# A change to a kernel

A Trainium2 kernel in raw Bass. Each change is traced through the code before it is run; then its result is given, and at the end why.

## The inputs

From the reference program:

~~~python
kernel_name = 'mk_dlrm_tower_d1_rec_r8_d4c152'
~~~

The reference program's inputs, by name, type and shape:

~~~text
dense_ctx: float32 [2048, 16]
ids: int32 [2048, 39]
tbl_0: float32 [1000, 32]
tbl_1: float32 [12500, 32]
tbl_2: float32 [1250, 32]
tbl_3: float32 [1250, 32]
tbl_4: float32 [1000, 32]
tbl_5: float32 [12500, 32]
tbl_6: float32 [1250, 32]
tbl_7: float32 [125000, 32]
tbl_8: float32 [1000, 32]
tbl_9: float32 [1000, 32]
tbl_10: float32 [125000, 32]
tbl_11: float32 [12500, 32]
tbl_12: float32 [125000, 32]
tbl_13: float32 [1250, 32]
tbl_14: float32 [125000, 32]
tbl_15: float32 [1250, 32]
tbl_16: float32 [1000, 32]
tbl_17: float32 [125000, 32]
tbl_18: float32 [1000, 32]
tbl_19: float32 [12500, 32]
tbl_20: float32 [1000, 32]
tbl_21: float32 [1250, 32]
tbl_22: float32 [12500, 32]
tbl_23: float32 [1250, 32]
tbl_24: float32 [1250, 32]
tbl_25: float32 [1250, 32]
tbl_26: float32 [125000, 32]
tbl_27: float32 [1250, 32]
tbl_28: float32 [1250, 32]
tbl_29: float32 [125000, 32]
tbl_30: float32 [1000, 32]
tbl_31: float32 [1000, 32]
tbl_32: float32 [1250, 32]
tbl_33: float32 [12500, 32]
tbl_34: float32 [1250, 32]
tbl_35: float32 [1000, 32]
tbl_36: float32 [1000, 32]
tbl_37: float32 [1000, 32]
tbl_38: float32 [1000, 32]
W_top1: float32 [208, 512]
b_top1: float32 [512]
W_top2: float32 [512, 256]
b_top2: float32 [256]
W_top3: float32 [256, 1]
L0_rec_W1: float32 [1521, 128]
L0_rec_W2: float32 [2496, 128]
~~~

## The kernel

This version passes the check below.

~~~python
from contextlib import ExitStack
import concourse.bass as bass
from concourse import mybir
F32 = mybir.dt.float32
BF16 = mybir.dt.bfloat16
I32 = mybir.dt.int32
ALU = mybir.AluOpType
ACT = mybir.ActivationFunctionType
FIELDS = 39
DIM = 32
BATCH = 2048
TILE = 128
GROUPS = 4
BLOCKS = TILE // GROUPS
ROUNDS = BATCH // (2 * TILE)
QUARTERS = 4
QCOLS = TILE * DIM // QUARTERS
QBLOCKS = BLOCKS // QUARTERS
HALF = QCOLS // 2
HID = 64
FIN2 = 128
COPIES = 3
ROWS = COPIES * FIELDS
SHIFTS = (FIELDS + 1) // 2
CHUNKS = -(-SHIFTS // COPIES)
LAST_ROWS = (SHIFTS - COPIES * (CHUNKS - 1)) * FIELDS
HALF_F = (FIELDS + 1) // 2
PADDED = 2 * HALF_F
GCOLS = 2 * GROUPS * HALF_F
GRAM_BATCHES = (3, 3, 2)
SELECTED = 3
TOP1, TOP2, CTX = 512, 256, 16
M1, M2 = TOP1 // 128, TOP2 // 128
PAIR = 2 * TILE
USES = SELECTED + 1
ORDER = (0, 1, 3, 2, 4, 5, 6)
BANK = {0: 0, 1: 1, 2: 0, "left": 1}
SELECT_AT = {False: {0: (2, 0), 1: ("left", 1), 3: (0, 1), 4: (1, 1)},
             True: {0: (2, 0), 4: ("left", 1), 5: (0, 1), 6: (1, 1)}}
LEFT_AT = {False: 2, True: 4}
PREPARE = {False: {"turn": (0, 0), "high": (0, 2), "rest": (0, 5), "mid": (0, 6), "low": (1, 3),
                   "cols": {(2, 0): (0,), (2, 1): (1,), (3, 0): (2,), (3, 1): (3,)}},
           True: {"turn": (2, 6), "high": (3, 0), "rest": (3, 0), "mid": (3, 1), "low": (3, 1),
                  "cols": {(3, 4): (0,), (3, 5): (1,), (3, 6): (2, 3)}}}
GRAM_AT = (4, 5, 6)
SPREAD_AT = {False: {0: (0, 1), 1: (2, 3), 2: (4,)}, True: {0: (0, 1, 2, 3, 4)}}
AUX_ROUND = 2 * (QUARTERS + QUARTERS * (1 + len(GRAM_BATCHES))) + 6
AUX_END = 1 + len(GRAM_BATCHES) + 6
Y_COPY = 2 * (1 + len(GRAM_BATCHES)) + 6
Y_LAST = AUX_END - QUARTERS
class Count:
    def __init__(self, start, n=0):
        self.start, self.n = start, n
    def next(self):
        self.n += 1
        return self.n
    def value(self, n=None):
        return self.start + (self.n if n is None else n)
def aux_start(i):
    return i * AUX_ROUND - (AUX_END - QUARTERS)
def product_rows(chunk):
    return LAST_ROWS if chunk == CHUNKS - 1 else ROWS
def is_shifted(chunk):
    return chunk >= SELECTED
def dlrm_tower(nc, dense_t, ids, tables, w1_pairs, w1_mirrored, w1_final, w2_pairs,
               w_top1, b_top1, w_top2, b_top2, w_top3, selection, ident, y):
    ctx = ExitStack()
    with ctx:
        def sb(name, shape, dt=F32):
            return ctx.enter_context(nc.sbuf_tensor(name, shape, dt))
        def pb(name, shape, dt=F32):
            return ctx.enter_context(nc.psum_tensor(name, shape, dt))
        def sem(name):
            return ctx.enter_context(nc.semaphore(name))
        w_pair = sb("w_pair", [ROWS, CHUNKS, HID])
        w_final = sb("w_final", [128, HALF_F, HID])
        w_second = sb("w_second", [128, HALF_F, FIN2])
        wt1_z1 = sb("wt1_z1", [128, TOP1])
        wt1_z2 = sb("wt1_z2", [128, TOP1])
        wt1_ctx = sb("wt1_ctx", [CTX, TOP1])
        wt2 = sb("wt2", [128, M1, TOP2])
        wt3 = sb("wt3", [128, M2])
        bias1 = sb("bias1", [128, M1])
        bias2 = sb("bias2", [128, M2])
        select = sb("select", [ROWS, 1 + CHUNKS, 128], BF16)
        eye_bf = sb("eye_bf", [128, 128], BF16)
        eye_f = sb("eye_f", [128, 128])
        ids_sb = [sb(f"ids_sb{p}", [TILE, FIELDS], I32) for p in range(2)]
        x_rows = [sb(f"x_rows{p}", [TILE, FIELDS * DIM]) for p in range(2)]
        x_gd = [sb(f"x_gd{p}", [128, PADDED, BLOCKS]) for p in range(2)]
        x_rest = sb("x_rest", [128, BLOCKS, FIELDS])
        x_parts = sb("x_parts", [128, BLOCKS, COPIES, FIELDS], BF16)
        x_cols = [sb(f"x_cols{p}", [ROWS, QUARTERS, QCOLS], BF16) for p in range(2)]
        left = [sb(f"left{q}", [ROWS, QCOLS]) for q in range(2)]
        product = [sb(f"product{c}", [ROWS, QCOLS]) for c in range(CHUNKS)]
        select_f = product[CHUNKS - 2][:].rearrange("r (c n) -> r c n", n=128)
        w_mirror = product[CHUNKS - 1][:, 0:CHUNKS * HID].rearrange("r (c k) -> r c k", k=HID)
        hidden = [sb(f"hidden{q}", [128, HALF]) for q in range(2)]
        hx = sb("hx", [128, BLOCKS, 2 * HID])
        x_diag = sb("x_diag", [128, BLOCKS, 2, GROUPS, HALF_F])
        gram_h = sb("gram_h", [128, HALF_F, PAIR])
        gram_x = sb("gram_x", [128, HALF_F, PAIR])
        z1 = sb("z1", [128, PAIR])
        z2 = sb("z2", [128, PAIR])
        ctx_t = sb("ctx_t", [CTX, PAIR])
        top1 = sb("top1", [128, M1, PAIR])
        top2 = sb("top2", [128, M2, PAIR])
        y_sb = sb("y_sb", [1, PAIR])
        selected_ps = [pb(f"selected_ps{s}", [128, QCOLS]) for s in range(2)]
        hidden_ps = [pb(f"hidden_ps{q}", [128, HALF]) for q in range(2)]
        aux_ps = [pb(f"aux_ps{n}", [128, HALF]) for n in range(2)]
        gathers_begun = sem("gathers_begun")
        consts = sem("consts_loaded")
        cast = sem("constants_cast")
        ids_loaded = [sem(f"ids_loaded{p}") for p in range(2)]
        gathered = [sem(f"gathered{p}") for p in range(2)]
        ctx_loaded = sem("ctx_loaded")
        cleared = sem("buffers_cleared")
        weights_ready = sem("pair_weights_summed")
        x_turned = sem("x_turned")
        high_ready = sem("high_part_ready")
        rest_ready = sem("rest_ready")
        mid_ready = sem("mid_part_ready")
        parts_ready = sem("x_parts_ready")
        spread = sem("x_spread")
        selected = sem("selected")
        left_copied = sem("left_copied")
        shifted = {c: sem(f"chunk{c}_shifted") for c in range(CHUNKS) if is_shifted(c)}
        products = sem("products_ready")
        summed = sem("products_summed")
        hidden_copied = sem("hidden_copied")
        aux_ready = sem("aux_ready")
        aux_copied = sem("aux_copied")
        y_free = sem("y_free")
        y_stored = sem("y_stored")
        CONSTS = [
            (w_pair[:], w1_pairs), (w_mirror, w1_mirrored), (eye_f[:], ident), (select_f, selection),
            (w_final[:], w1_final), (w_second[:], w2_pairs),
            (wt1_z1[0:HID, :], w_top1[0:HID, :]), (wt1_z1[HID:2 * HID, :], w_top1[0:HID, :]),
            (wt1_z2[:], w_top1[HID:HID + FIN2, :]), (wt1_ctx[:], w_top1[HID + FIN2:, :]),
            (wt2[:], w_top2.rearrange("(m p) n -> p m n", p=128)),
            (wt3[:], w_top3), (bias1[:], b_top1), (bias2[:], b_top2),
        ]
        block = ctx.enter_context(nc.Block())
        @block.sync
        def _(sp):
            def load_ids(i, p):
                sp.dma_start(ids_sb[p][:], ids[bass.ds((2 * i + p) * TILE, TILE), :])\
                  .then_inc(ids_loaded[p], 16)
            def load_ctx(i):
                sp.dma_start(ctx_t[:], dense_t[:, bass.ds(i * PAIR, PAIR)]).then_inc(ctx_loaded, 16)
            def store_y(i):
                last = isinstance(i, int) and i == ROUNDS
                sp.wait_ge(aux_copied, aux_start(i) + (Y_LAST if last else Y_COPY))
                sp.dma_start(y[:, bass.ds((i - 1) * PAIR, PAIR)], y_sb[:]).then_inc(y_stored, 16)
                sp.wait_ge(y_stored, 16 * i)
                sp.sem_inc(y_free, 1)
            def next_ids(i):
                for p in range(2):
                    sp.wait_ge(gathered[p], 16 * FIELDS * i)
                    load_ids(i, p)
            def shift_right_factors(n_quarter, left_q):
                for c in shifted:
                    step = ORDER.index(c)
                    if c == SELECTED:
                        sp.wait_ge(left_copied, n_quarter + 1)
                    if isinstance(n_quarter, int) and n_quarter == 0:
                        sp.wait_ge(weights_ready, 1)
                        sp.wait_ge(cast, 2)
                    else:
                        sp.wait_ge(summed, CHUNKS * n_quarter - CHUNKS + step + 1)
                    copies = product_rows(c) // FIELDS
                    for a in range(copies):
                        shift = COPIES * c + a
                        sp.dma_start(product[c][a * FIELDS:(a + 1) * FIELDS, :],
                                     left[left_q][shift:shift + FIELDS, :]).then_inc(shifted[c], 16)
            def round_(i, first=False, last=False):
                for n in range(2 * QUARTERS):
                    if n == 0 and not last:
                        next_ids(i + 1)
                    if n == 2 and not first:
                        store_y(i)
                        load_ctx(i)
                    if not (last and n == 2 * QUARTERS - 1):
                        shift_right_factors(2 * QUARTERS * i + n + 1, (n + 1) % 2)
            for p in range(2):
                load_ids(0, p)
            for dst, src in CONSTS:
                sp.dma_start(dst, src).then_inc(consts, 16)
            load_ctx(0)
            shift_right_factors(0, 0)
            round_(0, first=True)
            with sp.Fori(1, ROUNDS - 1) as i:
                round_(i)
            round_(ROUNDS - 1, last=True)
            store_y(ROUNDS)
        @block.gpsimd
        def _(pool):
            def gather(i, p, first):
                if not first:
                    pool.wait_ge(x_turned, 2 * i + p - 1)
                pool.wait_ge(ids_loaded[p], 16 * (i + 1))
                pool.sem_inc(gathers_begun, 1)
                for f in range(FIELDS):
                    pool.indirect_dma_start(
                        out=x_rows[p][:, f * DIM:(f + 1) * DIM], out_offset=None,
                        in_=tables[f], in_offset=bass.IndirectOffsetOnAxis(ap=ids_sb[p][:, f:f + 1], axis=0),
                    ).then_inc(gathered[p], 16)
            for p in range(2):
                gather(0, p, True)
            with pool.Fori(1, ROUNDS) as i:
                for p in range(2):
                    gather(i, p, False)
        @block.vector
        def _(dve):
            def turn(i, p):
                dve.wait_ge(gathered[p], 16 * FIELDS * (i + 1))
                nc.vector.transpose(x_gd[p][:, 0:FIELDS, :].rearrange("p f l -> p (f l)"),
                                    x_rows[p][:]).then_inc(x_turned, 1)
            def rest(t, p):
                dve.wait_ge(high_ready, t + 1)
                nc.vector.tensor_tensor(x_rest[:], x_gd[p][:, 0:FIELDS, :].rearrange("p f l -> p l f"),
                                        x_parts[:, :, 0, :], ALU.subtract).then_inc(rest_ready, 1)
            def low(t):
                dve.wait_ge(mid_ready, t + 1)
                nc.vector.tensor_tensor(x_parts[:, :, 2, :], x_rest[:], x_parts[:, :, 1, :],
                                        ALU.subtract).then_inc(parts_ready, 1)
            def round_(i, first=False, last=False):
                quarter = Count(2 * QUARTERS * i)
                prod = Count(2 * QUARTERS * CHUNKS * i)
                for p in range(2):
                    more = not (last and p == 1)
                    first_tile = first and p == 0
                    i_next, p_next = (i, 1) if p == 0 else (i + 1, 0)
                    t_next = 2 * i + p + 1
                    plan = PREPARE[first_tile]
                    for q in range(QUARTERS):
                        for step, c in enumerate(ORDER):
                            rows = product_rows(c)
                            if step == 0:
                                dve.wait_ge(left_copied, quarter.value() + 1)
                            if is_shifted(c):
                                dve.wait_ge(shifted[c], (quarter.value() + 1) * (16 * rows // FIELDS))
                                right = product[c][0:rows, :]
                            else:
                                dve.wait_ge(selected, quarter.value() * USES + c + 2)
                                if not (first_tile and q == 0):
                                    dve.wait_ge(summed, prod.value() + 1 - CHUNKS)
                                right = selected_ps[c % 2][0:rows, :]
                            prod.next()
                            nc.vector.tensor_tensor(product[c][0:rows, :], left[q % 2][0:rows, :],
                                                    right, ALU.mult).then_inc(products, 1)
                            if more and (q, step) == plan["turn"]:
                                if not first_tile:
                                    dve.wait_ge(spread, t_next - 1)
                                turn(i_next, p_next)
                            if more and (q, step) == plan["rest"]:
                                rest(t_next, p_next)
                            if more and (q, step) == plan["low"]:
                                low(t_next)
                        quarter.next()
            for p in range(2):
                nc.vector.memset(x_gd[p][:, FIELDS:PADDED, :], 0.0).then_inc(cleared, 1)
            nc.vector.memset(hx[:, :, HID + FIELDS:2 * HID], 0.0).then_inc(cleared, 1)
            nc.vector.memset(x_diag[:].rearrange("p l a g f -> p (l a g f)"), 0.0).then_inc(cleared, 1)
            nc.vector.memset(y_sb[:], 0.0).then_inc(y_free, 1)
            dve.wait_ge(consts, 16 * len(CONSTS))
            nc.vector.tensor_tensor(w_pair[:], w_pair[:], w_mirror, ALU.add).then_inc(weights_ready, 1)
            turn(0, 0)
            rest(0, 0)
            low(0)
            round_(0, first=True)
            with dve.Fori(1, ROUNDS - 1) as i:
                round_(i)
            round_(ROUNDS - 1, last=True)
        @block.scalar
        def _(act):
            def copy(out, in_):
                return nc.scalar.activation(out, in_, ACT.Copy)
            def high(t, p):
                act.wait_ge(x_turned, t + 1)
                copy(x_parts[:, :, 0, :], x_gd[p][:, 0:FIELDS, :].rearrange("p f l -> p l f"))\
                    .then_inc(high_ready, 1)
            def mid(t):
                act.wait_ge(rest_ready, t + 1)
                copy(x_parts[:, :, 1, :], x_rest[:]).then_inc(mid_ready, 1)
            def spread_x(p, part):
                if part == 0:
                    copy(hx[:, :, HID:HID + FIELDS], x_gd[p][:, 0:FIELDS, :].rearrange("p f l -> p l f"))
                    return
                rows = slice(DIM * (part - 1), DIM * part)
                last = copy(x_diag[rows, :, :, part - 1, :],
                            x_gd[p][rows, :, :].rearrange("p (f a) l -> p l a f", a=2))
                if part == GROUPS:
                    last.then_inc(spread, 1)
            def take_left(n_quarter, q):
                act.wait_ge(selected, n_quarter * USES + 1)
                copy(left[q % 2][:], selected_ps[1][0:ROWS, :]).then_inc(left_copied, 1)
            def take_hidden(n_summed, q):
                act.wait_ge(summed, n_summed)
                copy(hidden[q % 2][:], hidden_ps[q % 2][:]).then_inc(hidden_copied, 1)
            def aux(counts, work):
                n = counts.next()
                act.wait_ge(aux_ready, counts.value())
                work(aux_ps[(n - 1) % 2]).then_inc(aux_copied, 1)
            def x_turn(counts, p, q):
                aux(counts, lambda bank: copy(x_cols[p][:, q, :], bank[:].bitcast(BF16)[0:ROWS, :]))
            def hidden_turn(counts, q):
                out = hx[:, q * QBLOCKS:(q + 1) * QBLOCKS, 0:HID].rearrange("p (c m) k -> p m c k", c=2)
                aux(counts, lambda bank: copy(out, bank[:].rearrange("p (m c k) -> p m c k", c=2, k=HID)))
            def grams(counts, p, q, b):
                n = GRAM_BATCHES[b]
                l0 = q * QBLOCKS + sum(GRAM_BATCHES[:b])
                def work(bank):
                    view = bank[:, 0:n * GCOLS].rearrange("p (l a g f) -> p a l g f", a=2, g=GROUPS, f=HALF_F)
                    for to, rows in ((gram_h, 0), (gram_x, HID)):
                        cols = to[:, :, TILE * p:TILE * (p + 1)].rearrange("p f (g l) -> p l g f", g=GROUPS)
                        for a in range(2):
                            last = copy(cols[HID * a:HID * (a + 1), l0:l0 + n, :, :],
                                        view[rows:rows + HID, a, :, :, :])
                    return last
                aux(counts, work)
            def round_end(counts, what, i):
                def relu(out, bank, m0, bias, ms):
                    for k in range(ms):
                        last = nc.scalar.activation(out[:, m0 + k, :], bank[:, k * PAIR:(k + 1) * PAIR],
                                                    ACT.Relu, bias=bias[:, m0 + k:m0 + k + 1])
                    return last
                if what == "z":
                    aux(counts, lambda bank: copy(z2[:], bank[:, 0:PAIR]))
                    aux(counts, lambda bank: copy(z1[:], bank[:, 0:PAIR]))
                elif what == "top1":
                    aux(counts, lambda bank: relu(top1, bank, 0, bias1, 2))
                    aux(counts, lambda bank: relu(top1, bank, 2, bias1, 2))
                elif what == "top2":
                    aux(counts, lambda bank: relu(top2, bank, 0, bias2, 2))
                else:
                    act.wait_ge(y_free, i)
                    aux(counts, lambda bank: copy(y_sb[:], bank[0:1, 0:PAIR]))
            def quarter_end(counts, p, q):
                hidden_turn(counts, q)
                for b in range(len(GRAM_BATCHES)):
                    grams(counts, p, q, b)
            def round_(i, first=False, last=False):
                quarter = Count(2 * QUARTERS * i)
                aux_n = Count(QUARTERS if first else aux_start(i))
                for p in range(2):
                    more = not (last and p == 1)
                    p_next = 1 - p
                    t = 2 * i + p
                    plan = PREPARE[first and p == 0]
                    for q in range(QUARTERS):
                        before = (p, q - 1) if q else (1 - p, QUARTERS - 1)
                        has_before = not (first and (p, q) == (0, 0))
                        end_of_round = not first and (p, q) == (0, 1)
                        for step in range(CHUNKS):
                            if step == 0 and has_before:
                                take_hidden(quarter.value() * CHUNKS, before[1])
                            if q == 1:
                                for part in SPREAD_AT[end_of_round].get(step, ()):
                                    spread_x(p, part)
                            if step == 0 and end_of_round:
                                round_end(aux_n, "z", i)
                            if more and (q, step) in plan["cols"]:
                                for turned_q in plan["cols"][q, step]:
                                    x_turn(aux_n, p_next, turned_q)
                            if step == LEFT_AT[first and (p, q) == (0, QUARTERS - 1)] \
                                    and (more or q < QUARTERS - 1):
                                take_left(quarter.value() + 1, q + 1)
                            if step == 2 and has_before:
                                hidden_turn(aux_n, before[1])
                            if step == 2 and end_of_round:
                                round_end(aux_n, "top1", i)
                            if more and (q, step) == plan["high"]:
                                high(t + 1, p_next)
                            if has_before and step in GRAM_AT:
                                grams(aux_n, *before, GRAM_AT.index(step))
                            if end_of_round and step == 5:
                                round_end(aux_n, "top2", i)
                            if end_of_round and step == 6:
                                round_end(aux_n, "y", i)
                            if more and (q, step) == plan["mid"]:
                                mid(t + 1)
                        quarter.next()
                return aux_n
            act.wait_ge(cleared, 4)
            act.wait_ge(consts, 16 * len(CONSTS))
            copy(select[:], select_f).then_inc(cast, 1)
            copy(eye_bf[:], eye_f[:]).then_inc(cast, 1)
            high(0, 0)
            mid(0)
            aux_n = Count(0)
            for q in range(QUARTERS):
                x_turn(aux_n, 0, q)
                if q == 0:
                    take_left(0, 0)
            round_(0, first=True)
            with act.Fori(1, ROUNDS - 1) as i:
                round_(i)
            aux_n = round_(ROUNDS - 1, last=True)
            take_hidden(2 * QUARTERS * CHUNKS * ROUNDS, QUARTERS - 1)
            quarter_end(aux_n, 1, QUARTERS - 1)
            for step in ("z", "top1", "top2", "y"):
                round_end(aux_n, step, ROUNDS)
        @block.tensor
        def _(pe):
            def aux(counts, work, needs=None):
                n = counts.next()
                least = n - 2 if needs is None else max(n - 2, needs)
                if not isinstance(counts.start, int) or counts.start + least > 0:
                    pe.wait_ge(aux_copied, counts.value(least))
                work(aux_ps[(n - 1) % 2]).then_inc(aux_ready, 1)
                return n
            def x_turn(counts, t, p, q):
                if q == 0:
                    pe.wait_ge(parts_ready, t + 1)
                def work(bank):
                    for m in range(QBLOCKS):
                        last = nc.tensor.transpose(
                            bank[:].bitcast(BF16)[0:ROWS, m * 128:(m + 1) * 128],
                            x_parts[:, q * QBLOCKS + m, :, :].rearrange("p c f -> p (c f)"), eye_bf[:])
                    return last
                aux(counts, work)
            def hidden_turn(counts, n_copied, q):
                pe.wait_ge(hidden_copied, n_copied)
                def work(bank):
                    for m in range(HALF // 128):
                        cols = slice(m * 128, (m + 1) * 128)
                        last = nc.tensor.transpose(bank[:, cols], hidden[q % 2][:, cols], eye_f[:])
                    return last
                return aux(counts, work)
            def grams(counts, turned, n_spread, q, b):
                if b == 0:
                    pe.wait_ge(spread, n_spread)
                l0 = q * QBLOCKS + sum(GRAM_BATCHES[:b])
                def work(bank):
                    for m in range(GRAM_BATCHES[b]):
                        last = nc.tensor.matmul(
                            bank[:, m * GCOLS:(m + 1) * GCOLS], hx[:, l0 + m, :],
                            x_diag[:, l0 + m, :, :, :].rearrange("p a g f -> p (a g f)"),
                            start=True, stop=True)
                    return last
                return aux(counts, work, turned)
            def z_step(counts, needs):
                def second(bank):
                    for f in range(HALF_F):
                        last = nc.tensor.matmul(bank[:, 0:PAIR], w_second[:, f, :], gram_h[:, f, :],
                                                start=f == 0, stop=f == HALF_F - 1)
                    return last
                def first_(bank):
                    for f in range(HALF_F):
                        half = f % 2
                        last = nc.tensor.matmul(bank[HID * half:HID * (half + 1), 0:PAIR],
                                                w_final[:, f, :], gram_x[:, f, :],
                                                start=f < 2, stop=f >= HALF_F - 2)
                    return last
                aux(counts, second, needs)
                return aux(counts, first_, needs)
            def top1_step(counts, needs, i):
                pe.wait_ge(ctx_loaded, 16 * i)
                for h in range(2):
                    def work(bank):
                        for k in range(2):
                            cols = slice((2 * h + k) * 128, (2 * h + k + 1) * 128)
                            out = bank[:, k * PAIR:(k + 1) * PAIR]
                            nc.tensor.matmul(out, wt1_z1[:, cols], z1[:], start=True, stop=False)
                            nc.tensor.matmul(out, wt1_z2[:, cols], z2[:], start=False, stop=False)
                            last = nc.tensor.matmul(out, wt1_ctx[:, cols], ctx_t[:], start=False, stop=True)
                        return last
                    n = aux(counts, work, needs)
                return n
            def top2_step(counts, needs):
                def work(bank):
                    for k in range(M2):
                        out = bank[:, k * PAIR:(k + 1) * PAIR]
                        for m in range(M1):
                            last = nc.tensor.matmul(out, wt2[:, m, k * 128:(k + 1) * 128], top1[:, m, :],
                                                    start=m == 0, stop=m == M1 - 1)
                    return last
                return aux(counts, work, needs)
            def y_step(counts, needs):
                def work(bank):
                    for m in range(M2):
                        last = nc.tensor.matmul(bank[0:1, 0:PAIR], wt3[:, m:m + 1], top2[:, m, :],
                                                start=m == 0, stop=m == M2 - 1)
                    return last
                aux(counts, work, needs)
            def select_into(bank, what, p, q):
                chunk = 0 if what == "left" else 1 + what
                for h in range(2):
                    last = nc.tensor.matmul(selected_ps[bank][:, h * HALF:(h + 1) * HALF],
                                            select[:, chunk, :], x_cols[p][:, q, h * HALF:(h + 1) * HALF],
                                            start=True, stop=True)
                last.then_inc(selected, 1)
            def sum_products(chunk, q):
                rows = product_rows(chunk)
                for c in range(2):
                    last = nc.tensor.matmul(hidden_ps[q % 2][HID * c:HID * (c + 1), :],
                                            w_pair[0:rows, chunk, :],
                                            product[chunk][0:rows, c * HALF:(c + 1) * HALF],
                                            start=chunk == ORDER[0], stop=chunk == ORDER[-1])
                last.then_inc(summed, 1)
            def round_(i, first=False, last=False):
                quarter = Count(2 * QUARTERS * i)
                prod = Count(2 * QUARTERS * CHUNKS * i)
                aux_n = Count(QUARTERS if first else aux_start(i))
                for p in range(2):
                    more = not (last and p == 1)
                    t = 2 * i + p
                    plan = PREPARE[first and p == 0]
                    for q in range(QUARTERS):
                        before = (p, q - 1) if q else (1 - p, QUARTERS - 1)
                        has_before = not (first and (p, q) == (0, 0))
                        end_of_round = not first and (p, q) == (0, 1)
                        select_at = SELECT_AT[first and (p, q) == (0, QUARTERS - 1)]
                        for step, c in enumerate(ORDER):
                            prod.next()
                            if more and (q, step) in plan["cols"]:
                                for turned_q in plan["cols"][q, step]:
                                    x_turn(aux_n, t + 1, 1 - p, turned_q)
                                    if turned_q == 0:
                                        turned_0 = aux_n.n
                            if step in select_at:
                                what, ahead = select_at[step]
                                if more or q + ahead < QUARTERS:
                                    if (what, ahead) == (1, 1):
                                        pe.wait_ge(left_copied, quarter.value() + 2)
                                    else:
                                        pe.wait_ge(products, prod.value())
                                    if what == "left" and q == QUARTERS - 1:
                                        pe.wait_ge(aux_copied, aux_n.value(turned_0))
                                    select_into(BANK[what], what, (p + (q + ahead) // QUARTERS) % 2,
                                                (q + ahead) % QUARTERS)
                            pe.wait_ge(products, prod.value())
                            if step == 0 and (not first or p or q >= 2):
                                pe.wait_ge(hidden_copied, quarter.value() - 1)
                            sum_products(c, q)
                            if step == 0 and end_of_round:
                                z_n = z_step(aux_n, gram_n)
                            if step == 2 and has_before:
                                turned_n = hidden_turn(aux_n, quarter.value(), before[1])
                            if step == 2 and end_of_round:
                                top_n = top1_step(aux_n, z_n, i)
                            if has_before and step in GRAM_AT:
                                gram_n = grams(aux_n, turned_n, t + 1 if q else t, before[1], GRAM_AT.index(step))
                            if end_of_round and step == 5:
                                top_n = top2_step(aux_n, top_n)
                            if end_of_round and step == 6:
                                y_step(aux_n, top_n)
                        quarter.next()
                return aux_n
            pe.wait_ge(consts, 16 * len(CONSTS))
            pe.wait_ge(cast, 2)
            pe.wait_ge(cleared, 4)
            pe.wait_ge(weights_ready, 1)
            aux_n = Count(0)
            for q in range(QUARTERS):
                x_turn(aux_n, 0, 0, q)
                if q == 0:
                    pe.wait_ge(aux_copied, 1)
                    select_into(BANK["left"], "left", 0, 0)
                    select_into(BANK[0], 0, 0, 0)
            pe.wait_ge(aux_copied, QUARTERS)
            pe.wait_ge(left_copied, 1)
            select_into(BANK[1], 1, 0, 0)
            round_(0, first=True)
            with pe.Fori(1, ROUNDS - 1) as i:
                round_(i)
            aux_n = round_(ROUNDS - 1, last=True)
            turned_n = hidden_turn(aux_n, 2 * QUARTERS * ROUNDS, QUARTERS - 1)
            for b in range(len(GRAM_BATCHES)):
                gram_n = grams(aux_n, turned_n, 2 * ROUNDS, QUARTERS - 1, b)
            z_n = z_step(aux_n, gram_n)
            top_n = top1_step(aux_n, z_n, ROUNDS)
            top_n = top2_step(aux_n, top_n)
            y_step(aux_n, top_n)
def build(nc, a, out):
    dlrm_tower(nc, a["dense_t"], a["ids"], [a[f"tbl_{f}"] for f in range(FIELDS)], a["w1_pairs"],
               a["w1_mirrored"], a["w1_final"], a["w2_pairs"], a["w_top1"], a["b_top1"], a["w_top2"],
               a["b_top2"], a["w_top3"], a["selection"], a["ident"], out)
def lay_out(inputs):
    import numpy as np
    w1 = np.asarray(inputs["L0_rec_W1"]).reshape(FIELDS, FIELDS, 2 * HID)
    w2 = np.asarray(inputs["L0_rec_W2"]).reshape(FIELDS, HID, FIN2)
    i = np.arange(FIELDS)
    pairs = np.zeros((COPIES, FIELDS, CHUNKS, HID), np.float32)
    mirrored = np.zeros((COPIES, FIELDS, CHUNKS, HID), np.float32)
    selection = np.zeros((COPIES, FIELDS, 1 + CHUNKS, 128), np.float32)
    for a in range(COPIES):
        selection[:, i, 0, a * FIELDS + i] = 1.0
        for c in range(CHUNKS):
            shift = COPIES * c + a
            if shift >= SHIFTS:
                continue
            j = (i + shift) % FIELDS
            pairs[a, :, c] = w1[i, j, :HID]
            if shift:
                mirrored[a, :, c] = w1[j, i, :HID]
            selection[:, j, 1 + c, a * FIELDS + i] = 1.0
    final = np.zeros((HALF_F, 2, HID, HID), np.float32)
    second = np.zeros((HALF_F, 2, HID, FIN2), np.float32)
    for f in range(FIELDS):
        final[f // 2, f % 2, :FIELDS] = w1[:, f, HID:]
        second[f // 2, f % 2] = w2[f]
    arrays = {
        "dense_t": np.asarray(inputs["dense_ctx"]).T,
        "ids": np.asarray(inputs["ids"]),
        "w1_pairs": pairs.reshape(ROWS, CHUNKS, HID),
        "w1_mirrored": mirrored.reshape(ROWS, CHUNKS, HID),
        "w1_final": final.transpose(1, 2, 0, 3).reshape(128, HALF_F, HID),
        "w2_pairs": second.transpose(1, 2, 0, 3).reshape(128, HALF_F, FIN2),
        "w_top1": np.asarray(inputs["W_top1"]),
        "b_top1": np.asarray(inputs["b_top1"]).reshape(M1, 128).T,
        "w_top2": np.asarray(inputs["W_top2"]),
        "b_top2": np.asarray(inputs["b_top2"]).reshape(M2, 128).T,
        "w_top3": np.asarray(inputs["W_top3"]).reshape(M2, 128).T,
        "selection": selection.reshape(ROWS, 1 + CHUNKS, 128),
        "ident": np.eye(128, dtype=np.float32),
    }
    for f in range(FIELDS):
        arrays[f"tbl_{f}"] = np.asarray(inputs[f"tbl_{f}"])
    return {k: np.ascontiguousarray(v) for k, v in arrays.items()}
def kernel(**inputs):
    import concourse.bacc as bacc
    from concourse.bass_utils import run_bass_kernel_spmd
    arrays = lay_out(inputs)
    nc = bacc.Bacc("TRN2", target_bir_lowering=False, num_devices=1)
    args = {}
    for name, v in arrays.items():
        args[name] = nc.dram_tensor(f"in_{name}", v.shape, mybir.dt.from_np(v.dtype), kind="ExternalInput").ap()
    out = nc.dram_tensor("y_out", (1, BATCH), F32, kind="ExternalOutput").ap()
    build(nc, args, out)
    r = run_bass_kernel_spmd(nc, [{f"in_{k}": v for k, v in arrays.items()}], core_ids=[0])
    return r.results[0]["y_out"].reshape(BATCH, 1)
~~~

## The check

Each version is built for the chip and then run in the instruction-level simulator with its race detector on. The run must end, and the outputs must be finite and agree with the reference within bounds. A version can fail by a data race, a semaphore race, a deadlock, NaN or inf, wrong values, a read of memory that it has not written, or a refusal by the build. The simulator fills memory that was never written with NaN and refuses most reads of bytes that still belong to an earlier tile. The race detector takes semaphore waits and drains, with what follows from them, as order. Queue order serves between TensorE's matmuls and transposes, except in the row-tile case below; on another engine it does not order a compute instruction's write after an earlier compute instruction's read, whatever the distance. It also counts as data races, when nothing orders them, two engines on one PSUM bank and 32-partition quadrant, reads included; two matmuls from different row tiles of one tiling mode into one bank and quadrant; and two Pool instructions in which different Q7 cores both read or both write the same 16 partitions, the cores being counted from each operand's start partition. A wait on an engine's compute instruction covers its earlier compute instructions. Most reads of SBUF or PSUM bytes last written under another tensor's name are refused, padding included.

## Change 1, to the kernel above

~~~diff
--- before.py
+++ after.py
@@ -35,13 +35,13 @@
 USES = SELECTED + 1
 ORDER = (0, 1, 3, 2, 4, 5, 6)
 BANK = {0: 0, 1: 1, 2: 0, "left": 1}
-SELECT_AT = {False: {0: (2, 0), 1: ("left", 1), 3: (0, 1), 4: (1, 1)},
-             True: {0: (2, 0), 4: ("left", 1), 5: (0, 1), 6: (1, 1)}}
-LEFT_AT = {False: 2, True: 4}
-PREPARE = {False: {"turn": (0, 0), "high": (0, 2), "rest": (0, 5), "mid": (0, 6), "low": (1, 3),
-                   "cols": {(2, 0): (0,), (2, 1): (1,), (3, 0): (2,), (3, 1): (3,)}},
-           True: {"turn": (2, 6), "high": (3, 0), "rest": (3, 0), "mid": (3, 1), "low": (3, 1),
-                  "cols": {(3, 4): (0,), (3, 5): (1,), (3, 6): (2, 3)}}}
+SELECT_AT = {0: (2, 0), 1: ("left", 1), 3: (0, 1), 4: (1, 1)}
+LEFT_AT = 1
+PREPARE = {"turn": (0, 0), "high": (0, 2), "rest": (0, 5), "mid": (0, 6), "low": (1, 3)}
+COLS_AT = {(2, 0): 0, (2, 1): 1, (3, 0): 2, (3, 1): 3}
+ALL = slice(0, BLOCKS)
+AHEAD, OTHERS = slice(0, QBLOCKS), slice(QBLOCKS, BLOCKS)
+STARTED = 2
 GRAM_AT = (4, 5, 6)
 SPREAD_AT = {False: {0: (0, 1), 1: (2, 3), 2: (4,)}, True: {0: (0, 1, 2, 3, 4)}}
 AUX_ROUND = 2 * (QUARTERS + QUARTERS * (1 + len(GRAM_BATCHES))) + 6
@@ -217,23 +217,27 @@
                 dve.wait_ge(gathered[p], 16 * FIELDS * (i + 1))
                 nc.vector.transpose(x_gd[p][:, 0:FIELDS, :].rearrange("p f l -> p (f l)"),
                                     x_rows[p][:]).then_inc(x_turned, 1)
-            def rest(t, p):
-                dve.wait_ge(high_ready, t + 1)
-                nc.vector.tensor_tensor(x_rest[:], x_gd[p][:, 0:FIELDS, :].rearrange("p f l -> p l f"),
-                                        x_parts[:, :, 0, :], ALU.subtract).then_inc(rest_ready, 1)
-            def low(t):
-                dve.wait_ge(mid_ready, t + 1)
-                nc.vector.tensor_tensor(x_parts[:, :, 2, :], x_rest[:], x_parts[:, :, 1, :],
-                                        ALU.subtract).then_inc(parts_ready, 1)
+            def rest(n, p, blocks=ALL):
+                dve.wait_ge(high_ready, n)
+                nc.vector.tensor_tensor(x_rest[:, blocks, :],
+                                        x_gd[p][:, 0:FIELDS, blocks].rearrange("p f l -> p l f"),
+                                        x_parts[:, blocks, 0, :], ALU.subtract).then_inc(rest_ready, 1)
+            def low(n, blocks=ALL):
+                dve.wait_ge(mid_ready, n)
+                nc.vector.tensor_tensor(x_parts[:, blocks, 2, :], x_rest[:, blocks, :],
+                                        x_parts[:, blocks, 1, :], ALU.subtract).then_inc(parts_ready, 1)
+            def start(t):
+                turn(0, t)
+                for n, blocks in enumerate((AHEAD, OTHERS)):
+                    rest(2 * t + n + 1, t, blocks)
+                    low(2 * t + n + 1, blocks)
             def round_(i, first=False, last=False):
                 quarter = Count(2 * QUARTERS * i)
                 prod = Count(2 * QUARTERS * CHUNKS * i)
                 for p in range(2):
-                    more = not (last and p == 1)
-                    first_tile = first and p == 0
+                    more = not (last and p == 1 or first and p == 0)
                     i_next, p_next = (i, 1) if p == 0 else (i + 1, 0)
                     t_next = 2 * i + p + 1
-                    plan = PREPARE[first_tile]
                     for q in range(QUARTERS):
                         for step, c in enumerate(ORDER):
                             rows = product_rows(c)
@@ -244,21 +248,22 @@
                                 right = product[c][0:rows, :]
                             else:
                                 dve.wait_ge(selected, quarter.value() * USES + c + 2)
-                                if not (first_tile and q == 0):
+                                if not (first and (p, q) == (0, 0)):
                                     dve.wait_ge(summed, prod.value() + 1 - CHUNKS)
                                 right = selected_ps[c % 2][0:rows, :]
                             prod.next()
                             nc.vector.tensor_tensor(product[c][0:rows, :], left[q % 2][0:rows, :],
                                                     right, ALU.mult).then_inc(products, 1)
-                            if more and (q, step) == plan["turn"]:
-                                if not first_tile:
-                                    dve.wait_ge(spread, t_next - 1)
+                            if more and (q, step) == PREPARE["turn"]:
+                                dve.wait_ge(spread, t_next - 1)
                                 turn(i_next, p_next)
-                            if more and (q, step) == plan["rest"]:
-                                rest(t_next, p_next)
-                            if more and (q, step) == plan["low"]:
-                                low(t_next)
+                            if more and (q, step) == PREPARE["rest"]:
+                                rest(t_next + 1 + STARTED, p_next)
+                            if more and (q, step) == PREPARE["low"]:
+                                low(t_next + 1 + STARTED)
                         quarter.next()
+                    if first and p == 0:
+                        start(1)
             for p in range(2):
                 nc.vector.memset(x_gd[p][:, FIELDS:PADDED, :], 0.0).then_inc(cleared, 1)
             nc.vector.memset(hx[:, :, HID + FIELDS:2 * HID], 0.0).then_inc(cleared, 1)
@@ -266,9 +271,7 @@
             nc.vector.memset(y_sb[:], 0.0).then_inc(y_free, 1)
             dve.wait_ge(consts, 16 * len(CONSTS))
             nc.vector.tensor_tensor(w_pair[:], w_pair[:], w_mirror, ALU.add).then_inc(weights_ready, 1)
-            turn(0, 0)
-            rest(0, 0)
-            low(0)
+            start(0)
             round_(0, first=True)
             with dve.Fori(1, ROUNDS - 1) as i:
                 round_(i)
@@ -277,13 +280,13 @@
         def _(act):
             def copy(out, in_):
                 return nc.scalar.activation(out, in_, ACT.Copy)
-            def high(t, p):
+            def high(t, p, blocks=ALL):
                 act.wait_ge(x_turned, t + 1)
-                copy(x_parts[:, :, 0, :], x_gd[p][:, 0:FIELDS, :].rearrange("p f l -> p l f"))\
+                copy(x_parts[:, blocks, 0, :], x_gd[p][:, 0:FIELDS, blocks].rearrange("p f l -> p l f"))\
                     .then_inc(high_ready, 1)
-            def mid(t):
-                act.wait_ge(rest_ready, t + 1)
-                copy(x_parts[:, :, 1, :], x_rest[:]).then_inc(mid_ready, 1)
+            def mid(n, blocks=ALL):
+                act.wait_ge(rest_ready, n)
+                copy(x_parts[:, blocks, 1, :], x_rest[:, blocks, :]).then_inc(mid_ready, 1)
             def spread_x(p, part):
                 if part == 0:
                     copy(hx[:, :, HID:HID + FIELDS], x_gd[p][:, 0:FIELDS, :].rearrange("p f l -> p l f"))
@@ -341,14 +344,22 @@
                 hidden_turn(counts, q)
                 for b in range(len(GRAM_BATCHES)):
                     grams(counts, p, q, b)
+            def start(counts, t):
+                for blocks in (AHEAD, OTHERS):
+                    high(t, t, blocks)
+                for n, blocks in enumerate((AHEAD, OTHERS)):
+                    mid(2 * t + n + 1, blocks)
+                for q in range(QUARTERS):
+                    x_turn(counts, t, q)
+                    if q == 0:
+                        take_left(QUARTERS * t, 0)
             def round_(i, first=False, last=False):
                 quarter = Count(2 * QUARTERS * i)
                 aux_n = Count(QUARTERS if first else aux_start(i))
                 for p in range(2):
-                    more = not (last and p == 1)
+                    more = not (last and p == 1 or first and p == 0)
                     p_next = 1 - p
                     t = 2 * i + p
-                    plan = PREPARE[first and p == 0]
                     for q in range(QUARTERS):
                         before = (p, q - 1) if q else (1 - p, QUARTERS - 1)
                         has_before = not (first and (p, q) == (0, 0))
@@ -356,22 +367,20 @@
                         for step in range(CHUNKS):
                             if step == 0 and has_before:
                                 take_hidden(quarter.value() * CHUNKS, before[1])
+                            if step == LEFT_AT and (more or q < QUARTERS - 1):
+                                take_left(quarter.value() + 1, q + 1)
                             if q == 1:
                                 for part in SPREAD_AT[end_of_round].get(step, ()):
                                     spread_x(p, part)
                             if step == 0 and end_of_round:
                                 round_end(aux_n, "z", i)
-                            if more and (q, step) in plan["cols"]:
-                                for turned_q in plan["cols"][q, step]:
-                                    x_turn(aux_n, p_next, turned_q)
-                            if step == LEFT_AT[first and (p, q) == (0, QUARTERS - 1)] \
-                                    and (more or q < QUARTERS - 1):
-                                take_left(quarter.value() + 1, q + 1)
+                            if more and (q, step) in COLS_AT:
+                                x_turn(aux_n, p_next, COLS_AT[q, step])
                             if step == 2 and has_before:
                                 hidden_turn(aux_n, before[1])
                             if step == 2 and end_of_round:
                                 round_end(aux_n, "top1", i)
-                            if more and (q, step) == plan["high"]:
+                            if more and (q, step) == PREPARE["high"]:
                                 high(t + 1, p_next)
                             if has_before and step in GRAM_AT:
                                 grams(aux_n, *before, GRAM_AT.index(step))
@@ -379,21 +388,17 @@
                                 round_end(aux_n, "top2", i)
                             if end_of_round and step == 6:
                                 round_end(aux_n, "y", i)
-                            if more and (q, step) == plan["mid"]:
-                                mid(t + 1)
+                            if more and (q, step) == PREPARE["mid"]:
+                                mid(t + 2 + STARTED)
                         quarter.next()
+                    if first and p == 0:
+                        start(aux_n, 1)
                 return aux_n
             act.wait_ge(cleared, 4)
             act.wait_ge(consts, 16 * len(CONSTS))
             copy(select[:], select_f).then_inc(cast, 1)
             copy(eye_bf[:], eye_f[:]).then_inc(cast, 1)
-            high(0, 0)
-            mid(0)
-            aux_n = Count(0)
-            for q in range(QUARTERS):
-                x_turn(aux_n, 0, q)
-                if q == 0:
-                    take_left(0, 0)
+            start(Count(0), 0)
             round_(0, first=True)
             with act.Fori(1, ROUNDS - 1) as i:
                 round_(i)
@@ -411,9 +416,9 @@
                     pe.wait_ge(aux_copied, counts.value(least))
                 work(aux_ps[(n - 1) % 2]).then_inc(aux_ready, 1)
                 return n
-            def x_turn(counts, t, p, q):
-                if q == 0:
-                    pe.wait_ge(parts_ready, t + 1)
+            def x_turn(counts, q, n_ready=None):
+                if n_ready is not None:
+                    pe.wait_ge(parts_ready, n_ready)
                 def work(bank):
                     for m in range(QBLOCKS):
                         last = nc.tensor.transpose(
@@ -500,28 +505,41 @@
                                             product[chunk][0:rows, c * HALF:(c + 1) * HALF],
                                             start=chunk == ORDER[0], stop=chunk == ORDER[-1])
                 last.then_inc(summed, 1)
+            def start(counts, t):
+                for q in range(QUARTERS):
+                    if q < 2:
+                        x_turn(counts, q, 2 * t + q + 1)
+                    else:
+                        x_turn(counts, q)
+                    if q == 0:
+                        pe.wait_ge(aux_copied, counts.value())
+                        if t:
+                            pe.wait_ge(products, QUARTERS * CHUNKS)
+                        select_into(BANK["left"], "left", t, 0)
+                        select_into(BANK[0], 0, t, 0)
+                pe.wait_ge(aux_copied, counts.value())
+                pe.wait_ge(left_copied, QUARTERS * t + 1)
+                select_into(BANK[1], 1, t, 0)
             def round_(i, first=False, last=False):
                 quarter = Count(2 * QUARTERS * i)
                 prod = Count(2 * QUARTERS * CHUNKS * i)
                 aux_n = Count(QUARTERS if first else aux_start(i))
                 for p in range(2):
-                    more = not (last and p == 1)
+                    more = not (last and p == 1 or first and p == 0)
                     t = 2 * i + p
-                    plan = PREPARE[first and p == 0]
                     for q in range(QUARTERS):
                         before = (p, q - 1) if q else (1 - p, QUARTERS - 1)
                         has_before = not (first and (p, q) == (0, 0))
                         end_of_round = not first and (p, q) == (0, 1)
-                        select_at = SELECT_AT[first and (p, q) == (0, QUARTERS - 1)]
                         for step, c in enumerate(ORDER):
                             prod.next()
-                            if more and (q, step) in plan["cols"]:
-                                for turned_q in plan["cols"][q, step]:
-                                    x_turn(aux_n, t + 1, 1 - p, turned_q)
-                                    if turned_q == 0:
-                                        turned_0 = aux_n.n
-                            if step in select_at:
-                                what, ahead = select_at[step]
+                            if more and (q, step) in COLS_AT:
+                                turned_q = COLS_AT[q, step]
+                                x_turn(aux_n, turned_q, None if turned_q else t + 2 + STARTED)
+                                if turned_q == 0:
+                                    turned_0 = aux_n.n
+                            if step in SELECT_AT:
+                                what, ahead = SELECT_AT[step]
                                 if more or q + ahead < QUARTERS:
                                     if (what, ahead) == (1, 1):
                                         pe.wait_ge(left_copied, quarter.value() + 2)
@@ -548,21 +566,14 @@
                             if end_of_round and step == 6:
                                 y_step(aux_n, top_n)
                         quarter.next()
+                    if first and p == 0:
+                        start(aux_n, 1)
                 return aux_n
             pe.wait_ge(consts, 16 * len(CONSTS))
             pe.wait_ge(cast, 2)
             pe.wait_ge(cleared, 4)
             pe.wait_ge(weights_ready, 1)
-            aux_n = Count(0)
-            for q in range(QUARTERS):
-                x_turn(aux_n, 0, 0, q)
-                if q == 0:
-                    pe.wait_ge(aux_copied, 1)
-                    select_into(BANK["left"], "left", 0, 0)
-                    select_into(BANK[0], 0, 0, 0)
-            pe.wait_ge(aux_copied, QUARTERS)
-            pe.wait_ge(left_copied, 1)
-            select_into(BANK[1], 1, 0, 0)
+            start(Count(0), 0)
             round_(0, first=True)
             with pe.Fori(1, ROUNDS - 1) as i:
                 round_(i)
~~~

### Trace

1. Hunks in order.
- Constants: `SELECT_AT` and `LEFT_AT` lose the first-tile variant; `LEFT_AT` becomes 1 (was 2); `PREPARE` is flat; `COLS_AT`, `AHEAD` (blocks 0-7), `OTHERS` (8-31) and `STARTED = 2` are new.
- Vector: `rest`/`low` take absolute counts and block slices; `start(t)` runs before round 0 and after tile 0; `more` is false for tile 0.
- Scalar: `high`/`mid` sliced; new `start`; `take_left` moves to step 1, before the spread copies.
- Tensor: `x_turn(counts, q, n_ready)`, new `start`, flat plans.
- Semaphores touched, among others: `high_ready`, `rest_ready`, `mid_ready`, `parts_ready`, `left_copied`, `selected`, `products`, `aux_*`, `spread`.

2. Part counts. Tiles 0 and 1 each give two increments: `rest_ready` 1,2 then 3,4. Tile t≥2 should reach t+3. Vector at tile t_next=2i+p+1 waits `t_next + 1 + STARTED` = t_next+3, which is 5 at t_next=2. Before it, `high` totals 4, so 5 needs tile 2's `high`. `mid(t + 2 + STARTED)` with t_next=t+1 is t_next+3. `x_turn` uses `t + 2 + STARTED`, the same. Last tile 15: 18 = 4+14. Counts agree.

3. `start(0)` cross-engine order. Vector: turn, rest A (high≥1), low A (mid≥1), rest B (high≥2), low B (mid≥2). Scalar: high A, high B, mid A (rest≥1), mid B (rest≥2). Vector's low A needs mid A, which needs rest A; no cycle. The sliced views of one tensor are disjoint by blocks. Low A reads `x_rest` written by rest A on its own engine: mid A waited on `rest_ready`, and low A waits on mid A, so it is ordered through that.

4. Slice legality. `x_gd[p][:, 0:FIELDS, blocks].rearrange("p f l -> p l f")` has steps 32 and 1 over 39 and 8 or 24: three dims. `x_parts[:, blocks, 0, :]` also has three dims. Both fit the existing operand form.

5. Does `start(1)` overwrite `x_parts`/`x_rest` while tile 0 is still in use? Scalar `high(1)` waits `x_turned` ≥ 2; Vector's turn(0,1) has no spread wait, but writes `x_gd[1]`, whose earlier writer is only its own memset of pad fields 39, disjoint from 0:39. `x_rows[1]` is read after `gathered[1]`. `x_parts` was read by TensorE transposes of tile 0, finished before `aux_copied` ≥ 4, which Scalar itself observed through `aux_ready` 4. Vector's rest B then writes `x_rest` after waiting high ≥ 4, which follows Scalar's mid B of tile 0: Scalar's `high_ready` increment comes later on Scalar, and a wait on an engine's compute instruction covers its earlier compute instructions. For rest A, high≥3 likewise. Low A writes part 2 after mid≥3, itself later than those aux waits.

6. `turn(0, t)` passes i=0, p=t: waits `16*39*1` on `gathered[p]`. Gather of i≥1 waits `x_turned` 2i+p-1: i=1,p=0 waits 1, tile 0 turned; p=1 waits 2. Fine. Turn of tile 2 at round 0, p=1, q 0 step 0 waits `spread` ≥ t_next-1 = 1: tile 0's spread, at Scalar q=1 of tile 0. Also `x_gd[0]` was read by `rest` on Vector itself and by `high` before spread on Scalar. Covered. Turn writes `x_gd[0]` after Vector reads it in rest; low/mid chain observed rest of tile 0 by Scalar, so ordered.

7. Aux numbering. Tile 0, round 0, starts at `Count(QUARTERS)`=4. In tile 0: q=0 none; q=1..3: 1 hidden + 3 grams each, 12. Then `start(aux_n, 1)` adds 4 → n=16, value 20. Scalar and Tensor add the same. Tile 1: quarters q=0..3 have 16 before-parts plus 4 cols. Old total: 12+4+16+4 = 36; unchanged. `aux_start(1)` = 46-6... `AUX_ROUND` = 2*(4+16)+6=46, `AUX_END`=10, so aux_start(1)=40 = 4+36. Agrees. Is the order alike? In tile 0 old order had cols at q 3 steps 4-6; now after all grams on both engines. In tile 1, Scalar per step: x_turn, hidden_turn, grams; Tensor x_turn, ..., hidden_turn, grams. At (2,0),(2,1) x_turn first; hidden at step 2; same order.

8. Tensor `start(counts,1)`: `counts.value()` after q=0's x_turn is its number, so `aux_copied` ≥ 17 covers `x_cols[1]` quarter 0. The left select writes `selected_ps[1]`; last reader was Vector product c=1 of tile 0 quarter 3, covered by `products` ≥ 28; previous left there read by Scalar earlier. It also covers bank 0's reader c=2. In `start(0)`, `select_into(BANK[0])` follows in another tensor. `select_into(1)` after `left_copied` ≥ 5 covers Scalar's read of the left. Its x_cols quarter 0 is ready.

9. Does `selected` order match? Per quarter 4: left, 0, 1, 2. Tile 0 quarter 3: `if more or q + ahead < QUARTERS` allows only (2,0). So `selected` after quarter 3's chunk 2 is 16; start gives 17 left, 18 c0, 19 c1. Scalar `take_left(4, 0)` waits 4*4+1=17. Vector quarter 4 c=0 waits 18. Good. Normal quarter: step 0 selects chunk 2 (count 4k+4), step 1 left (4k+5). Scalar `take_left(quarter+1)` waits 4(k+1)+1. Good.

10. Can the chain stall? Tensor's start x_turn q=0 waits `parts_ready` ≥ 3, needing Vector's `start(1)` after tile 0's products; those need tensor `summed` and shifts. Last product is quarter 3 step 6, then Tensor sums it, then start. Sync: shift for n=4 waits `left_copied` ≥ 5, provided by Scalar's take_left in start. Sync's own order: at n=2 of round 0 nothing; `load_ctx` at round i≥1. Scalar's start: high waits `x_turned` 2; before it, tile 0's grams of quarter 2 done. Tensor's x_turn waits `aux_copied` n-2, Scalar reaches them. No cycle. Vector's quarter 4 first waits `left_copied` 5, after start.

11. Scalar take_left at step 1, (quarter+1): writes `left[(q+1)%2]`. Who read that buffer? Products of quarter k-1 on Vector, and Sync's shifting DMAs of quarter k-1. Old position was step 2, after the same. At step 0, `take_hidden(quarter*7)` waited `summed` ≥ 7k, meaning all products of quarter k-1 done, whose shifted chunks waited on the DMAs. Only `has_before` fails at quarter 0, writing `left[1]` first time. With start for quarter 4: writes `left[0]`, last read by quarter 2; take_hidden at quarter 3 waited `summed` ≥ 21. Covered.

12. Does take_left ahead of step 1's spread, and of hidden_turn, deadlock? Tensor's left select at step 1 waits `products` value (step 1's product), prior to hidden_turn at step 2. At end_of_round q=1, Scalar does `round_end "z"` at step 0 first; Tensor's z at step 0 precedes. Then take_left at step 1. With COLS (2,1): Tensor x_turn at step 1 precedes the left select; Scalar now does take_left before x_turn at step 1. Tensor x_turn 1 needs `aux_copied` n-2: the quarter's x_turn 0 is n-1, so n-2 is the prior gram, copied before. The select then proceeds and raises `selected`; Scalar takes left, then turn. At (3,1): x_turn 3 likewise, n-2 is earlier. But the left select at q=3 waits `aux_copied, aux_n.value(turned_0)`: turned_0 is quarter 0's turn at q=2, Scalar copied it long before. No cycle.

13. q=3, tile 0: Scalar skips take_left since `more` is false; Tensor skips left. `spread` in tile 0: `SPREAD_AT[False]` at q=1, unaffected; its `hx` columns HID.. were free. For tile 1 at q=1, grams of tile 0's quarter 3 read `hx`/`x_diag` in tile 1 q=0, steps 4-6. Spread at q=1 step 0 on Scalar follows its gram copies (aux_ready), closed.

14. `x_cols[p]` reuse: `start(1)` writes `x_cols[1]` first time. Tile 2's turns in tile 1 write `x_cols[0]`, read by selects of tile 0 quarter 3. Scalar observed selected ≥17 via take_left(4). Fine.

15. Bank conflict in start: transposes write `aux_ps`, waiting `aux_copied` n-2, i.e. same bank freed. For q=0 in start(1), n=13 in count, waits value(11)=15. Step-0 product of quarter 4 chunk 2's select at step 0 waits `products` ≥ prod value 29; that product c=0 reads `selected_ps[0]`, freed. Left at step 1 waits 30, c=1 read bank 1. Good. Hidden for quarter 3 taken at tile 1 q=0: `summed` ≥ 28. `hidden_ps` guard `not first or p or q >= 2` unchanged.

16. `parts_ready` waits: start(0) q=0 ≥1, q=1 ≥2; later quarters sit in OTHERS, covered by 2. Quarter 0 transposes read blocks 0-7 = AHEAD. Scalar's `high` B of tile 0 races Tensor? Disjoint blocks. `select` and `eye_bf` cast waits unchanged; `product[5]` written by quarter 0 shifts after `cast` ≥2 and `weights_ready`, unchanged.

17. Weighing: no fault remains in the traced places. The riskiest new access is the left select into `selected_ps[1]` in `start(1)`, closed by `pe.wait_ge(products, QUARTERS * CHUNKS)`. Next is the rewrite of `x_parts` by tile 1, closed by Scalar's own `aux_ready` waits. The forecast is that the version runs to the end with right values.

Verdict before the run: it passes the check (chance of passing: 86 in 100).

### Result

The version passed the check.

## Why change 1 passed

A near version failed with a data race:

~~~text
RaceCondition: Single-core race (core 0)
READ(x_gd0) without proper synchronization with prior op WRITE(x_gd0) which is DVE instruction #46, but this READ is only synchronized with DVE instructions through #45.
Prior Instruction I-1205 : DVE StreamTranspose wait:S[gathered0]>=1248 out=[dt.float32@x_gd0_set:[[1280, 128], [1, 1248]]] in=[dt.float32@x_rows0_set:[[1248, 128], [1, 1248]]]  update:S[x_turned]++1
[cut]
~~~

From that version to this one:

~~~diff
--- before.py
+++ after.py
@@ -259,7 +259,7 @@
                                 turn(i_next, p_next)
                             if more and (q, step) == PREPARE["rest"]:
-                                rest(t_next + STARTED, p_next)
+                                rest(t_next + 1 + STARTED, p_next)
                             if more and (q, step) == PREPARE["low"]:
-                                low(t_next + STARTED)
+                                low(t_next + 1 + STARTED)
                         quarter.next()
                     if first and p == 0:
@@ -390,5 +390,5 @@
                                 round_end(aux_n, "y", i)
                             if more and (q, step) == PREPARE["mid"]:
-                                mid(t + 1 + STARTED)
+                                mid(t + 2 + STARTED)
                         quarter.next()
                     if first and p == 0:
@@ -536,5 +536,5 @@
                             if more and (q, step) in COLS_AT:
                                 turned_q = COLS_AT[q, step]
-                                x_turn(aux_n, turned_q, None if turned_q else t + 1 + STARTED)
+                                x_turn(aux_n, turned_q, None if turned_q else t + 2 + STARTED)
                                 if turned_q == 0:
                                     turned_0 = aux_n.n
~~~

The easiest place to break was the part counts. `start(0)` and `start(1)` each raise `high_ready` twice, to 2 and then 4; every later tile raises it once, so tile 2's `high` brings 5.

The passing line is `rest(t_next + 1 + STARTED, p_next)`. At t_next = 2 it waits for 5. Scalar's `high` for tile 2 first waits `x_turned` 3, so that wait covers the Vector turn that wrote `x_gd0`.

The near version's `rest(t_next + STARTED, p_next)` waits for 4, already raised in `start(1)`. Its message names the unordered write: I-1205, waiting `S[gathered0]>=1248`, which is 16 × 39 × 2, so the turn of tile 2. The reader is not named; likely it is Vector's own `rest`, because `high` keeps its `x_turned` wait. A value one too small lets the read go with order only through the instruction before the turn (#45 against #46).

The rule comes from the message together with a skill page: the Trainium skill's VectorE page says the DRAIN does not make a read-after-write between two consecutive Vector instructions safe, and that a semaphore or one intervening instruction removes the stale read. Here five products stand between the turn and `rest`, so the refusal rests on the check, which does not take Vector queue order as order. The kernel before the change was protected by `dve.wait_ge(high_ready, t + 1)`, with one increment per tile. Chip behaviour: not run.

The trace in hindsight. Step 12 has one wrong detail: for the even tiles from round 1 on, the aux work two before the second turn is the `y` copy and not a gram. Scalar makes that copy earlier too, so no stall follows. Step 2 decided it: `high_ready` totals 4 after both starts, so 5 needs tile 2's `high`, and tile 15 gives 18 = 4 + 14. That is the count the near version has one too small. Step 17 named the left select in `start(1)` as riskiest, closed by the `products` wait of 28; the near run shows the part count to be the tighter place, which step 2 had already closed. The pass settles, for the simulator, the stall questions of steps 10 and 12 and the reuse of `x_parts` and `x_rest` in step 5.

To carry over. When some tiles begin to raise a semaphore twice, recompute every later wait value from the running total and check that it needs the current tile's own increment, above all where that wait also orders a same-engine Vector read after a Vector write.
